# The ELU step between layers (class Elu and its two callers): both ReLU halves moved from the vector engine to the scalar engine

A Trainium2 kernel in raw Bass, reviewed for correctness before it was run.

## The reference

~~~python
import numpy as np
import jax
import jax.numpy as jnp
def _softmax(x, axis=-1):
    return jax.nn.softmax(x, axis=axis)
def _gelu(x):
    return jax.nn.gelu(x, approximate=True)
def _silu(x):
    return jax.nn.silu(x)
def _sigmoid(x):
    return jax.nn.sigmoid(x)
def _layernorm(x, axis=-1, eps=1e-05):
    m = jnp.mean(x, axis=axis, keepdims=True)
    v = jnp.var(x, axis=axis, keepdims=True)
    return (x - m) / jnp.sqrt(v + eps)
def _scatter_add(tgt, idx, src, axis=0):
    return tgt.at[idx].add(src)
def _segment_sum(src, seg, n):
    return jax.ops.segment_sum(src, seg, n)
kernel_name = 'mk_gnn_preln_d4_gnn_r8_35d8ca'
def setup_inputs(seed: int=0):
    np.random.seed(seed)
    _w = jnp.asarray
    def _rec_inputs():
        import jax
        import jax.numpy as jnp
        _gk = jax.random.key(seed)
        x = -0.0005121 + 1.001 * jax.random.normal(jax.random.fold_in(_gk, 1), (12500, 64), jnp.float32)
        _s = jax.random.randint(jax.random.fold_in(_gk, 2), (100000,), 0, 12500, jnp.int32)
        _d = jax.random.randint(jax.random.fold_in(_gk, 3), (100000,), 0, 12500, jnp.int32)
        _loop = jnp.arange(12500, dtype=jnp.int32)
        src = jnp.concatenate([_s, _d, _loop])
        dst = jnp.concatenate([_d, _s, _loop])
        _o = jnp.argsort(dst, stable=True)
        src = src[_o]
        dst = dst[_o]
        edge_attr_32 = 0.000102155 + 1.00015 * jax.random.normal(jax.random.fold_in(_gk, 13), (212500, 32), jnp.float32)
        return (x, src, dst, edge_attr_32)
    x, src, dst, edge_attr_32 = _rec_inputs()
    def _L0_gnn_setup():
        import jax, jax.numpy as jnp
        import numpy as np
        N, D, H, E = (6250, 64, 4, 100000)
        key = jax.random.key(seed)
        k1, k2, k3, k4, k5 = jax.random.split(key, 5)
        inputs = jax.random.normal(k1, (N, D), dtype=jnp.float32)
        Wh = jax.random.normal(k2, (H, D, D), dtype=jnp.float32) * (1.414 / np.sqrt(D))
        weight = jax.random.normal(k3, (H * D, D), dtype=jnp.float32) * (1.414 / np.sqrt(H * D))
        src = jax.random.randint(k4, (E,), 0, N, dtype=jnp.int64)
        dst = jax.random.randint(k5, (E,), 0, N, dtype=jnp.int64)
        return {'inputs': inputs, 'Wh': Wh, 'weight': weight, 'src': src, 'dst': dst}
    _L0_gnn_all = _L0_gnn_setup()
    _L0_gnn_in = {k: v for k, v in _L0_gnn_all.items() if k in ('Wh', 'weight')}
    del _L0_gnn_all
    def _L1_gnn_setup():
        import jax, jax.numpy as jnp
        import numpy as np
        N, E, D = (12500, 200000, 64)
        key = jax.random.key(seed)
        k1, k2, k3, k4 = jax.random.split(key, 4)
        x = jax.random.normal(k1, (N, D), dtype=jnp.float32)
        edge_index = jax.random.randint(k2, (2, E), 0, N, dtype=jnp.int64)
        W = jax.random.normal(k3, (D, 2 * D), dtype=jnp.float32) * 0.05
        b = jax.random.normal(k4, (D,), dtype=jnp.float32) * 0.05
        return {'x': x, 'edge_index': edge_index, 'W': W, 'b': b}
    _L1_gnn_all = _L1_gnn_setup()
    _L1_gnn_in = {k: v for k, v in _L1_gnn_all.items() if k in ('W', 'b')}
    del _L1_gnn_all
    def _L2_gnn_setup():
        import jax, jax.numpy as jnp
        import numpy as np
        N, E = (6250, 80000)
        IN_DIM, HID, OUT_DIM, HEADS = (64, 128, 64, 8)
        HC = HID // HEADS
        def _p(k, shape, fan_in):
            return jax.random.normal(k, shape, jnp.float32) / np.float32(np.sqrt(fan_in))
        def add_self_loops(ei, n):
            loop = jnp.arange(n, dtype=ei.dtype)
            return jnp.concatenate([ei, jnp.stack([loop, loop])], axis=1)
        def gat_conv(x, ei, W, a_src, a_dst, b, heads, out_ch):
            n = x.shape[0]
            h = (x @ W).reshape(n, heads, out_ch)
            alpha_src = jnp.sum(h * a_src, axis=-1)
            alpha_dst = jnp.sum(h * a_dst, axis=-1)
            src, dst = (ei[0], ei[1])
            e = jax.nn.leaky_relu(alpha_src[src] + alpha_dst[dst], 0.2)
            m = jax.ops.segment_max(e, dst, num_segments=n)
            ex = jnp.exp(e - m[dst])
            s = jax.ops.segment_sum(ex, dst, num_segments=n)
            alpha = ex / (s[dst] + 1e-16)
            out = jax.ops.segment_sum(alpha[:, :, None] * h[src], dst, num_segments=n)
            return out.reshape(n, heads * out_ch) + b
        key = jax.random.key(seed)
        ks = jax.random.split(key, 20)
        x = jax.random.normal(ks[0], (N, IN_DIM), jnp.float32)
        edge_index = jax.random.randint(ks[1], (2, E), 0, N, dtype=jnp.int64)
        return {'x': x, 'edge_index': edge_index, 'W1': _p(ks[2], (IN_DIM, HEADS * HC), IN_DIM), 'as1': _p(ks[3], (HEADS, HC), HC), 'ad1': _p(ks[4], (HEADS, HC), HC), 'b1': jnp.zeros((HEADS * HC,), jnp.float32), 'W2': _p(ks[5], (HID, HEADS * HC), HID), 'as2': _p(ks[6], (HEADS, HC), HC), 'ad2': _p(ks[7], (HEADS, HC), HC), 'b2': jnp.zeros((HEADS * HC,), jnp.float32), 'W3': _p(ks[8], (HID, OUT_DIM), HID), 'as3': _p(ks[9], (1, OUT_DIM), OUT_DIM), 'ad3': _p(ks[10], (1, OUT_DIM), OUT_DIM), 'b3': jnp.zeros((OUT_DIM,), jnp.float32), 'Wp': _p(ks[11], (OUT_DIM, OUT_DIM), OUT_DIM), 'bp': jnp.zeros((OUT_DIM,), jnp.float32)}
    _L2_gnn_all = _L2_gnn_setup()
    _L2_gnn_in = {k: v for k, v in _L2_gnn_all.items() if k in ('W1', 'as1', 'ad1', 'b1', 'W2', 'as2', 'ad2', 'b2', 'W3', 'as3', 'ad3', 'b3', 'Wp', 'bp')}
    del _L2_gnn_all
    def _L3_gnn_setup():
        import jax, jax.numpy as jnp
        import numpy as np
        N_NODES = 12500
        N_EDGES = 125000
        N_GRAPHS = 64
        D_X = 64
        D_EDGE = 32
        H1, O1 = (128, 64)
        H2, O2 = (128, 64)
        key = jax.random.key(seed)
        ks = jax.random.split(key, 16)
        s = 0.05
        return {'x': jax.random.normal(ks[0], (N_NODES, D_X), jnp.float32), 'edge_index': jax.random.randint(ks[1], (2, N_EDGES), 0, N_NODES, jnp.int32), 'edge_attr': jax.random.normal(ks[2], (N_EDGES, D_EDGE), jnp.float32), 'u': jax.random.normal(ks[3], (N_GRAPHS,), jnp.float32), 'batch': jax.random.randint(ks[4], (N_NODES,), 0, N_GRAPHS, jnp.int32), 'W1a': jax.random.normal(ks[5], (D_X + D_EDGE, H1), jnp.float32) * s, 'b1a': jnp.zeros((H1,), jnp.float32), 'W1b': jax.random.normal(ks[6], (H1, H1), jnp.float32) * s, 'b1b': jnp.zeros((H1,), jnp.float32), 'W1c': jax.random.normal(ks[7], (H1, O1), jnp.float32) * s, 'b1c': jnp.zeros((O1,), jnp.float32), 'W2a': jax.random.normal(ks[8], (D_X + O1 + 1, H2), jnp.float32) * s, 'b2a': jnp.zeros((H2,), jnp.float32), 'W2b': jax.random.normal(ks[9], (H2, O2), jnp.float32) * s, 'b2b': jnp.zeros((O2,), jnp.float32)}
    _L3_gnn_all = _L3_gnn_setup()
    _L3_gnn_in = {k: v for k, v in _L3_gnn_all.items() if k in ('u', 'W1a', 'b1a', 'W1b', 'b1b', 'W1c', 'b1c', 'W2a', 'b2a', 'W2b', 'b2b')}
    del _L3_gnn_all
    return {'x': x, 'src': src, 'dst': dst, 'edge_attr_32': edge_attr_32, 'L0_gnn_Wh': _L0_gnn_in['Wh'], 'L0_gnn_weight': _L0_gnn_in['weight'], 'L1_gnn_W': _L1_gnn_in['W'], 'L1_gnn_b': _L1_gnn_in['b'], 'L2_gnn_W1': _L2_gnn_in['W1'], 'L2_gnn_as1': _L2_gnn_in['as1'], 'L2_gnn_ad1': _L2_gnn_in['ad1'], 'L2_gnn_b1': _L2_gnn_in['b1'], 'L2_gnn_W2': _L2_gnn_in['W2'], 'L2_gnn_as2': _L2_gnn_in['as2'], 'L2_gnn_ad2': _L2_gnn_in['ad2'], 'L2_gnn_b2': _L2_gnn_in['b2'], 'L2_gnn_W3': _L2_gnn_in['W3'], 'L2_gnn_as3': _L2_gnn_in['as3'], 'L2_gnn_ad3': _L2_gnn_in['ad3'], 'L2_gnn_b3': _L2_gnn_in['b3'], 'L2_gnn_Wp': _L2_gnn_in['Wp'], 'L2_gnn_bp': _L2_gnn_in['bp'], 'L3_gnn_u': _L3_gnn_in['u'], 'L3_gnn_W1a': _L3_gnn_in['W1a'], 'L3_gnn_b1a': _L3_gnn_in['b1a'], 'L3_gnn_W1b': _L3_gnn_in['W1b'], 'L3_gnn_b1b': _L3_gnn_in['b1b'], 'L3_gnn_W1c': _L3_gnn_in['W1c'], 'L3_gnn_b1c': _L3_gnn_in['b1c'], 'L3_gnn_W2a': _L3_gnn_in['W2a'], 'L3_gnn_b2a': _L3_gnn_in['b2a'], 'L3_gnn_W2b': _L3_gnn_in['W2b'], 'L3_gnn_b2b': _L3_gnn_in['b2b']}
def reference(x, src, dst, edge_attr_32, L0_gnn_Wh, L0_gnn_weight, L1_gnn_W, L1_gnn_b, L2_gnn_W1, L2_gnn_as1, L2_gnn_ad1, L2_gnn_b1, L2_gnn_W2, L2_gnn_as2, L2_gnn_ad2, L2_gnn_b2, L2_gnn_W3, L2_gnn_as3, L2_gnn_ad3, L2_gnn_b3, L2_gnn_Wp, L2_gnn_bp, L3_gnn_u, L3_gnn_W1a, L3_gnn_b1a, L3_gnn_W1b, L3_gnn_b1b, L3_gnn_W1c, L3_gnn_b1c, L3_gnn_W2a, L3_gnn_b2a, L3_gnn_W2b, L3_gnn_b2b):
    import jax
    import jax.numpy as jnp
    def _L0_gnn_ref(inputs, Wh, weight, src, dst):
        import jax, jax.numpy as jnp
        import numpy as np
        N, D, H, E = (6250, 64, 4, 100000)
        n, d = inputs.shape
        h = inputs
        a = jnp.einsum('nd,hde->nhe', h, Wh)
        scores = jnp.sum(a * h[:, None, :], axis=-1) / jnp.sqrt(jnp.asarray(d, h.dtype))
        attn = jax.nn.softmax(scores, axis=0)
        msg = h[src][:, None, :] * attn[src][:, :, None]
        neigh = jax.ops.segment_sum(msg, dst, num_segments=n)
        out = neigh.reshape(n, -1) @ weight
        return jax.nn.elu(out)
    def _L1_gnn_ref(x, edge_index, W, b):
        import jax, jax.numpy as jnp
        import numpy as np
        N, E, D = (12500, 200000, 64)
        row, col = (edge_index[0], edge_index[1])
        msg = jax.nn.relu(jnp.concatenate([x[row], x[col]], axis=-1) @ W.T + b)
        agg = jax.ops.segment_sum(msg, row, num_segments=x.shape[0])
        out = jax.nn.relu(jnp.concatenate([x, agg], axis=-1) @ W.T + b)
        return out
    def _L2_gnn_ref(x, edge_index, W1, as1, ad1, b1, W2, as2, ad2, b2, W3, as3, ad3, b3, Wp, bp):
        import jax, jax.numpy as jnp
        import numpy as np
        N, E = (6250, 80000)
        IN_DIM, HID, OUT_DIM, HEADS = (64, 128, 64, 8)
        HC = HID // HEADS
        def _p(k, shape, fan_in):
            return jax.random.normal(k, shape, jnp.float32) / np.float32(np.sqrt(fan_in))
        def add_self_loops(ei, n):
            loop = jnp.arange(n, dtype=ei.dtype)
            return jnp.concatenate([ei, jnp.stack([loop, loop])], axis=1)
        def gat_conv(x, ei, W, a_src, a_dst, b, heads, out_ch):
            n = x.shape[0]
            h = (x @ W).reshape(n, heads, out_ch)
            alpha_src = jnp.sum(h * a_src, axis=-1)
            alpha_dst = jnp.sum(h * a_dst, axis=-1)
            src, dst = (ei[0], ei[1])
            e = jax.nn.leaky_relu(alpha_src[src] + alpha_dst[dst], 0.2)
            m = jax.ops.segment_max(e, dst, num_segments=n)
            ex = jnp.exp(e - m[dst])
            s = jax.ops.segment_sum(ex, dst, num_segments=n)
            alpha = ex / (s[dst] + 1e-16)
            out = jax.ops.segment_sum(alpha[:, :, None] * h[src], dst, num_segments=n)
            return out.reshape(n, heads * out_ch) + b
        n = x.shape[0]
        ei = add_self_loops(edge_index, n)
        h = gat_conv(x, ei, W1, as1, ad1, b1, HEADS, HC)
        h = jax.nn.elu(h)
        h = gat_conv(h, ei, W2, as2, ad2, b2, HEADS, HC)
        h = jax.nn.elu(h)
        h = gat_conv(h, ei, W3, as3, ad3, b3, 1, OUT_DIM)
        h = h @ Wp + bp
        nrm = jnp.linalg.norm(h, axis=-1, keepdims=True)
        return h / jnp.maximum(nrm, 1e-12)
    def _L3_gnn_ref(x, edge_index, edge_attr, u, batch, W1a, b1a, W1b, b1b, W1c, b1c, W2a, b2a, W2b, b2b):
        import jax, jax.numpy as jnp
        import numpy as np
        N_NODES = 12500
        N_EDGES = 125000
        N_GRAPHS = 64
        D_X = 64
        D_EDGE = 32
        H1, O1 = (128, 64)
        H2, O2 = (128, 64)
        sender, receiver = (edge_index[0], edge_index[1])
        agg = jnp.concatenate([x[sender], edge_attr], axis=1)
        h = jax.nn.relu(agg @ W1a + b1a)
        h = jax.nn.relu(h @ W1b + b1b)
        upd = h @ W1c + b1c
        n = x.shape[0]
        sums = jax.ops.segment_sum(upd, receiver, num_segments=n)
        cnt = jax.ops.segment_sum(jnp.ones((upd.shape[0], 1), upd.dtype), receiver, num_segments=n)
        out = sums / jnp.maximum(cnt, 1.0)
        u_col = u.reshape(-1, 1)
        agg2 = jnp.concatenate([x, out, u_col[batch]], axis=1)
        h2 = jax.nn.relu(agg2 @ W2a + b2a)
        return h2 @ W2b + b2b
    edge_index = jnp.stack([src, dst])
    batch0 = jnp.zeros((12500,), jnp.int32)
    h = jnp.maximum(_layernorm(x, axis=-1), 0.0)
    x = x + _L0_gnn_ref(h, L0_gnn_Wh, L0_gnn_weight, src, dst)
    h = jnp.maximum(_layernorm(x, axis=-1), 0.0)
    x = x + _L1_gnn_ref(h, edge_index, L1_gnn_W, L1_gnn_b)
    h = jnp.maximum(_layernorm(x, axis=-1), 0.0)
    x = x + _L2_gnn_ref(h, edge_index, L2_gnn_W1, L2_gnn_as1, L2_gnn_ad1, L2_gnn_b1, L2_gnn_W2, L2_gnn_as2, L2_gnn_ad2, L2_gnn_b2, L2_gnn_W3, L2_gnn_as3, L2_gnn_ad3, L2_gnn_b3, L2_gnn_Wp, L2_gnn_bp)
    h = jnp.maximum(_layernorm(x, axis=-1), 0.0)
    x = x + _L3_gnn_ref(h, edge_index, edge_attr_32, L3_gnn_u, batch0, L3_gnn_W1a, L3_gnn_b1a, L3_gnn_W1b, L3_gnn_b1b, L3_gnn_W1c, L3_gnn_b1c, L3_gnn_W2a, L3_gnn_b2a, L3_gnn_W2b, L3_gnn_b2b)
    return x
_drawn_inputs = setup_inputs
def setup_inputs(seed=0):
    import zlib
    import numpy as np
    out = dict(_drawn_inputs(seed))
    spreads = {'L2_gnn_b1': (0.0, 2.0),
     'L2_gnn_b2': (0.0, 2.0),
     'L2_gnn_b3': (0.0, 2.0),
     'L2_gnn_bp': (0.0, 2.0),
     'L3_gnn_b1a': (0.0, 0.8),
     'L3_gnn_b1b': (0.0, 2.0),
     'L3_gnn_b1c': (0.0, 2.0),
     'L3_gnn_b2a': (0.0, 2.0),
     'L3_gnn_b2b': (0.0, 0.8)}
    factors = {'edge_attr_32': 8.0,
     'L0_gnn_Wh': 33.954,
     'L0_gnn_weight': 33.672,
     'L2_gnn_as1': 200.0,
     'L2_gnn_ad1': 200.0,
     'L2_gnn_as2': 200.0,
     'L2_gnn_ad2': 200.0,
     'L2_gnn_as3': 200.0,
     'L2_gnn_ad3': 200.0,
     'L3_gnn_u': 35.688,
     'L3_gnn_W1a': 8.0,
     'L3_gnn_W1b': 8.0,
     'L3_gnn_W1c': 7.139,
     'L1_gnn_b': 2.918,
     'L2_gnn_W1': 64.0,
     'L2_gnn_W2': 45.682,
     'L2_gnn_W3': 36.463,
     'L2_gnn_Wp': 21.196}
    for name, (base, spread) in spreads.items():
        noise = np.random.default_rng([zlib.crc32(name.encode()), seed]).standard_normal(out[name].shape)
        drawn = base * np.exp(spread * noise) if base else spread * noise
        out[name] = jnp.asarray(drawn.astype(out[name].dtype))
    for name, factor in factors.items():
        out[name] = (out[name] * factor).astype(out[name].dtype)
    return out
~~~

## The kernel before

This version passed the check below.

Parts that the change does not touch are left out, as marked.

~~~python
from contextlib import ExitStack
import numpy as np
import concourse.bass as bass
from concourse import mybir
F32 = mybir.dt.float32
BF16 = mybir.dt.bfloat16
I32 = mybir.dt.int32
ALU = mybir.AluOpType
ACT = mybir.ActivationFunctionType
AX = mybir.AxisListType
P = 128
N = 12500
E = 212500
D = 64
DE = 32
NT = -(-N // P)
NP = NT * P
GT = 16
GROUP = GT * P
NG = -(-E // (4 * GROUP)) * 4
IT = NG // 2
T = NG * GT
EP = T * P
TB = T // P
HEADS, CH = 8, 16
H0 = 4
BIG = 1.0e38
SKIP = 1 << 20
EPS = 1e-5
RMAX, RADD = bass.bass_isa.ReduceOp.max, bass.bass_isa.ReduceOp.add
QT = 4
QUADS = GT // QT
BANK = 512
CHUNK = NT // 7
CHUNKS = [slice(t, t + CHUNK) for t in range(0, NT, CHUNK)]
G4 = range(4)
B2 = range(2)
TURNS = NG // len(G4)
REAL = [min(GT, max(0, -(-E // P) - ((TURNS - 1) * len(G4) + k) * GT)) for k in G4]
# ... lines 40 to 51 left out
class Phase:
# ... lines 53 to 57 left out
    def sb(self, name, shape, dt=F32):
        return self.stack.enter_context(self.nc.sbuf_tensor(f"{self.name}_{name}", shape, dt))
    def ps(self, name, shape, dt=F32):
        return self.stack.enter_context(self.nc.psum_tensor(f"{self.name}_{name}", shape, dt))
    def sem(self, name):
        s = self.nc.alloc_semaphore(f"{self.name}_{name}")
        self.sems.append(s)
        return s
    def prime(self):
        self.primes += 1
        return self.nc.dram_tensor(f"{self.name}_prime{self.primes}", (16, 1), F32, kind="Internal").ap()
# ... lines 69 to 124 left out
class Kernel:
# ... lines 126 to 128 left out
    def sb(self, name, shape, dt=F32):
        return self.top.enter_context(self.nc.sbuf_tensor(name, shape, dt))
    def dram(self, name, shape, dt=F32):
        return self.nc.dram_tensor(name, shape, dt, kind="Internal").ap()
    def constants(self):
# ... lines 134 to 152 left out
        self.attr_copied = self.nc.alloc_semaphore("attr_copied")
# ... lines 154 to 239 left out
    def first_pass(self, table, out, last):
        ph = Phase(self.nc, "e0")
        U = len(G4) * QUADS
# ... lines 243 to 552 left out
    def sort(self):
# ... lines 554 to 574 left out
        U = 2 * GT
# ... lines 576 to 605 left out
        def vector(e):
# ... lines 607 to 619 left out
            def place(it, k):
# ... lines 621 to 627 left out
                e.wait_ge(numbers.sem, numbers.at(it, 5 * k + 4))
                e.tensor_tensor(dest[k][:, :], dest[k][:, :], tmp[k][:, 0], ALU.bitwise_or).then_inc(numbers.sem, 1)
                e.wait_ge(numbers.sem, numbers.at(it, 5 * k + 5))
                e.tensor_tensor(dest[k][:, :], dest[k][:, :], tmp[k][:, 1], ALU.bitwise_or).then_inc(placed.sem, 1)
            with e.Fori(0, IT) as it:
                for k in B2:
# ... lines 634 to 687 left out
        def scalar(e):
# ... lines 689 to 695 left out
            def distance(it, s):
                e.wait_ge(bcast.sem, bcast.at(it, s + 1))
                e.wait_ge(hotted_t.sem, hotted_t.at(it, s - 1))
                e.activation(dist[s % 2][:, :], ps_hi[s % 2][:, 0:P], ACT.Abs, scale=-1.0, bias=self.iota_part[:, :]).then_inc(bc_seen.sem, 1)
            def one_hot_t(it, s):
                e.wait_ge(bc_seen.sem, bc_seen.at(it, s + 1))
                e.wait_ge(looked.sem, looked.at(it, s - 1))
                e.activation(hot_t[s % 2][:, :], dist[s % 2][:, :], ACT.Relu, scale=-1.0, bias=one[:, :]).then_inc(hotted_t.sem, 1)
            with e.Fori(0, IT) as it:
                for s in range(U):
# ... lines 706 to 732 left out
    def sort_rows(self):
        ph = Phase(self.nc, "sort1")
        n4 = len(G4)
        U = n4 * QUADS
        OCT = GT // 2
# ... lines 738 to 860 left out
        def vector(e):
# ... lines 862 to 865 left out
            e.memset(before[:, 0:QT - 1, :], 1.0).then_inc(ready, 1)
            e.tensor_copy(before[:, QT - 1, :], self.below[:, :]).then_inc(ready, 1)
            e.wait_ge(ready, 3)
            stepped(e, (4, next_numbered), (3, dve_hot), (2, dve_rank), (0, dve_base))
# ... lines 870 to 912 left out
        def act_hot(e, it, q):
# ... lines 914 to 919 left out
            e.wait_ge(updated.sem, updated.at(it, q - 3))
            e.activation(hot_hi[q % 4][:, :, :], dist_h[q % 2][:, :, :], ACT.Relu, scale=-1.0, bias=one[:, :]).then_inc(hotted_hi.sem, 1)
        def act_hot_t(e, it, q):
            e.wait_ge(bcast.sem, bcast.at(it, q + 1))
            e.activation(dist[q % 2][:, :, :], ps_hi[q % 2][:, :, :], ACT.Abs, scale=-1.0, bias=self.iota_part[:, :]).then_inc(bc_seen.sem, 1)
            e.wait_ge(bc_seen.sem, bc_seen.at(it, q + 1))
            e.wait_ge(looked.sem, looked.at(it, q - 3))
            e.activation(hot_t[q % 4][:, :, :], dist[q % 2][:, :, :], ACT.Relu, scale=-1.0, bias=one[:, :]).then_inc(hotted_t.sem, 1)
        def act_table(e, it, q):
            e.wait_ge(updated.sem, updated.at(it, q + 1))
# ... lines 930 to 974 left out
    def carried_pass(self, values, out, last):
# ... lines 976 to 981 left out
        U = n4 * QUADS
        CUTS = 8
# ... lines 984 to 1079 left out
        def vector(e):
# ... lines 1081 to 1089 left out
            def even_rests(it, q):
                if q % 2 == 0:
# ... lines 1092 to 1094 left out
                    e.scalar_tensor_tensor(rest[q % 4][:, :, :], rows[k][:, tiles, 1:], 0.0, cut[q % CUTS][:, 0],
                                           ALU.max, ALU.subtract).then_inc(less_even.sem, 1)
            e.wait_ge(group_in, 16)
            e.tensor_copy(self.group_key[:, 1, :], group_f[:, :]).then_inc(group_known, 1)
# ... lines 1099 to 1103 left out
        def scalar(e):
            def first_part(it, q):
# ... lines 1106 to 1108 left out
                if q % 2:
                    e.wait_ge(cut_3.sem, cut_3.at(it, q + 1 - n4))
                    e.activation(rest[q % 4][:, :, :], rows[k][:, tiles, 1:], ACT.Relu).then_inc(relued.sem, 1)
                e.activation(cut[q % CUTS][:, 0], rows[k][:, tiles, 1:], ACT.Relu).then_inc(cut_1.sem, 1)
            def second_part(it, q):
                less = less_odd if q % 2 else less_even
# ... lines 1115 to 1140 left out
    def gat_pass(self, name, table, out, last, values, heads, ch):
        ph = Phase(self.nc, name)
        U = len(G4) * QUADS
        HF = heads * ch
        FG, FO = HF + heads, HF + 2 * heads
# ... lines 1146 to 1153 left out
        PW = 256 if FG > P else P
# ... lines 1155 to 1165 left out
        W = GT * heads
# ... lines 1167 to 1271 left out
        def pe_stage(e, it, new, mid, old):
# ... lines 1273 to 1289 left out
            if mid is not None:
                e.wait_ge(topped.sem, topped.at(it, mid + 1))
                e.transpose(up[mid % 2][:, 0, :], top[:, :], self.ident[:, :]).then_inc(top_down.sem, 1)
                e.wait_ge(exped.sem, exped.at(it, mid + 1))
                e.wait_ge(message.sem, message.at(it, mid - 1))
                e.transpose(down[mid % 2][:, :], ex[:, :], self.ident[:, :]).then_inc(ex_down.sem, 1)
            sums(3)
        def dve_stage(e, it, new, mid, old):
# ... lines 1298 to 1301 left out
            if mid is not None:
# ... lines 1303 to 1309 left out
                e.wait_ge(added.sem, added.at(it, mid + 1))
                e.scalar_tensor_tensor(score[0:W, :], total[0:W, :], 0.2, total[0:W, :], ALU.mult, ALU.max).then_inc(leaked.sem, 1)
                e.wait_ge(leaked.sem, leaked.at(it, mid + 1))
                e.wait_ge(masked.sem, masked.at(it, mid + 1))
                e.tensor_tensor_scan(run[0:W, :], m[0:W, 0:P], score[0:W, :], 0.0, ALU.add, ALU.max).then_inc(scanned.sem, 1)
                e.wait_ge(scanned.sem, scanned.at(it, mid + 1))
                e.wait_ge(ex_down.sem, ex_down.at(it, mid))
                e.tensor_tensor_scan(top[0:W, ::-1], m[0:W, P:0:-1], run[0:W, ::-1], 0.0, ALU.add, ALU.max).then_inc(topped.sem, 1)
                e.wait_ge(topped.sem, topped.at(it, mid + 1))
                e.tensor_tensor(less[0:W, :], score[0:W, :], top[0:W, :], ALU.subtract).then_inc(lessened.sem, 1)
# ... lines 1320 to 1335 left out
        def act_stage(e, it, new, mid, old):
# ... lines 1337 to 1347 left out
            if mid is not None:
                e.wait_ge(lessened.sem, lessened.at(it, mid + 1))
                e.wait_ge(ex_down.sem, ex_down.at(it, mid))
                e.activation(ex[0:W, :], less[0:W, :], ACT.Exp).then_inc(exped.sem, 1)
                e.wait_ge(top_down.sem, top_down.at(it, mid + 1))
                e.wait_ge(stored[mid % 2].sem, stored[mid % 2].at(it, mid // 2))
# ... lines 1354 to 1373 left out
        def vector(e):
# ... lines 1375 to 1379 left out
            e.memset(top[:, :], 0.0).then_inc(edges, 1)
            e.memset(ex[:, :], 0.0).then_inc(edges, 1)
            e.wait_ge(edges, 6)
            staged(e, dve_stage)
# ... lines 1384 to 1396 left out
    def attr_pass(self, name, table, out, last, weights, own_weights):
        ph = Phase(self.nc, name)
        n4, H = len(G4), 2 * D
        U = n4 * QUADS
# ... lines 1401 to 1490 left out
        def dve_own(e, b):
            n = own_quads[b].stop - own_quads[b].start
            e.wait_ge(own_made, b + 1)
            e.tensor_copy(self.feat[:, own_quads[b], :], ps_second[b % 2][:, 0:n, :]).then_inc(own_read, 1)
        def pe_attr(e, it, q):
            k, tiles = at(q)
# ... lines 1497 to 1526 left out
        def dve_message(e, it, q):
            k, tiles = at(q)
            e.wait_ge(second.sem, second.at(it, q + 1))
            e.tensor_scalar(got[k % n4][:, tiles, :], ps_second[q % 2][:, :, :], 0.0, None, ALU.max).then_inc(message.sem, 1)
        def act_attr(e, it, q):
            e.wait_ge(attr_up.sem, attr_up.at(it, q + 1))
            e.wait_ge(first.sem, first.at(it, q - 3))
            e.activation(attr_t[q % 4][:, :], ps_at[q % 2][:, 0:P], ACT.Copy).then_inc(attr_down.sem, 1)
        def act_relu(e, it, q):
            e.wait_ge(first.sem, first.at(it, q + 1))
            e.wait_ge(second.sem, second.at(it, q - 3))
            e.activation(h_t[q % 4][:, :, :], ps_first[q % 2][:, :, :], ACT.Relu, bias=bias_a[:, :]).then_inc(relued.sem, 1)
        def act_equal(e, it, q):
            k, tiles = at(q)
# ... lines 1541 to 1583 left out
        def vector(e):
            e.sem_inc(message.sem, message.ahead)
            e.memset(self.feat[:, :, D:D + 1], 1.0).then_inc(widened, 1)
            e.tensor_scalar(self.feat[:, :, D + 1], self.count[:, 0, :], 1.0, None, ALU.min).then_inc(widened, 1)
            e.wait_ge(folded, 2)
            e.tensor_copy(w_own[D:K2, :], ps_sum[0][D:K2, 0, :]).then_inc(folds_read, 1)
# ... lines 1590 to 1611 left out
    def finish_sums(self, name, s, out, last, FO, heads=0):
        HF = FO - 2 * heads
# ... lines 1614 to 1623 left out
        NQ = len(quads)
        if heads:
            H = slice(0, heads)
# ... lines 1627 to 1640 left out
        F = HF if heads else FO
# ... lines 1642 to 1657 left out
        def tensor(e):
            e.wait_ge(loaded, 16)
            n = 0
            for to, cols, f in ins:
                for b0, m in quads:
                    if n >= NQ:
                        e.wait_ge(kept, n - NQ + 1)
                    for i in range(m):
                        last_i = e.transpose(ps[n % NQ][0:f, i, :], rows[:, b0 + i, cols], self.ident[:, :])
                    last_i.then_inc(turned, 1)
                    n += 1
            if heads:
# ... lines 1670 to 1673 left out
                e.wait_ge(kept, ups)
                e.wait_ge(exped, 2)
                e.wait_ge(picked, 3)
                for j, (t0, w) in enumerate(spans):
# ... lines 1678 to 1688 left out
            for b0, m in quads:
                for i in range(m):
                    last_i = e.transpose(ps[b0 // QT][:, i, 0:F], run[0:F, (b0 + i) * P:(b0 + i + 1) * P], self.ident[0:F, 0:F])
                last_i.then_inc(turned, 1)
        def scalar(e):
            n = 0
            for to, cols, f in ins:
                for b0, m in quads:
                    n += 1
                    e.wait_ge(turned, n)
                    e.activation(to[0:f, b0 * P:(b0 + m) * P], ps[(n - 1) % NQ][0:f, 0:m, :].rearrange("p a b -> p (a b)"), ACT.Copy).then_inc(kept, 1)
            if heads:
                e.wait_ge(less, 1)
                e.activation(scale[:, :], scale[:, :], ACT.Exp).then_inc(exped, 1)
                e.wait_ge(less, 2)
                e.activation(decay[:, :], decay[:, :], ACT.Exp).then_inc(exped, 1)
                e.wait_ge(m_up, 1)
                e.activation(rows[:, :, HF + heads:FO], small[0], ACT.Copy).then_inc(m_in, 1)
# ... lines 1707 to 1709 left out
            for b0, m in quads:
                n += 1
                e.wait_ge(turned, n)
                e.activation(rows[:, b0:b0 + m, 0:F], ps[b0 // QT][:, 0:m, 0:F], ACT.Copy).then_inc(kept, 1)
        def vector(e):
# ... lines 1715 to 1732 left out
            e.wait_ge(kept, NQ)
            e.tensor_tensor_scan(m_run[:, 1:T + 1], neg[:, :], m_t[:, :], 0.0, ALU.add, ALU.max).then_inc(maxed, 1)
            e.wait_ge(maxed, 1)
            e.tensor_tensor(scale[:, :], m_t[:, :], m_run[:, 1:T + 1], ALU.subtract).then_inc(less, 1)
            e.tensor_tensor(decay[:, :], m_run[:, 0:T], neg[:, :], ALU.add).then_inc(ve, 1)
            e.wait_ge(ve, c(1))
            e.tensor_tensor(decay[:, :], decay[:, :], m_run[:, 1:T + 1], ALU.subtract).then_inc(less, 1)
            e.wait_ge(exped, 1)
            e.wait_ge(kept, 2 * NQ)
            e.tensor_tensor(s_t[:, :], s_t[:, :], scale[:, :], ALU.mult).then_inc(ve, 1)
            e.wait_ge(ve, c(1))
            e.wait_ge(exped, 2)
            e.tensor_tensor_scan(s_run[:, 1:T + 1], decay[:, :], s_t[:, :], 0.0, ALU.mult, ALU.add).then_inc(summed, 1)
            for j, (t0, w) in enumerate(spans):
# ... lines 1747 to 1759 left out
    def block0(self):
# ... lines 1761 to 1764 left out
        PAIRS = NT // 2
# ... lines 1766 to 1786 left out
        DUALS = -(-CHUNK // 4)
# ... lines 1788 to 1819 left out
        def tensor(e):
            e.wait_ge(wh_in, 32)
            for j in range(n_chunks):
                norm.ready(e, j)
                for v in B2:
# ... lines 1825 to 1827 left out
                    for i, b in enumerate(range(pairs.start, pairs.stop)):
                        last = e.transpose(ps_t[u % 2][:, i, :], h[:, 2 * b:2 * b + 2, :].rearrange("p t c -> p (t c)"), self.ident[:, :])
                    last.then_inc(turned, 1)
                for d in range(DUALS):
                    g, t0, m = dual(j, d)
# ... lines 1833 to 1858 left out
        def in_order(e):
# ... lines 1860 to 1864 left out
            e.wait_ge(ve, 3)
            e.tensor_reduce(any_p[:, :], falls[:, :], AX.X, ALU.max).then_inc(found, 1)
        def vector(e):
            e.wait_ge(x_in[0], 16)
# ... lines 1869 to 1885 left out
        def scalar(e):
            def keep(j, v):
                u, pairs = turn(j, v)
                e.wait_ge(turned, u + 1)
                e.activation(h_t[:, pairs, :], ps_t[u % 2][:, 0:pairs.stop - pairs.start, :], ACT.Copy).then_inc(kept, 1)
            norm.scalar(e, 0)
# ... lines 1892 to 1922 left out
        def vector(e):
            c = Count()
            e.wait_ge(real, 1)
            e.tensor_reduce(top[:, :], att[:, :, :].rearrange("p t h -> p h t"), AX.X, ALU.max).then_inc(topped, 1)
            e.wait_ge(top_done, 1)
            e.tensor_tensor(att[:, :, :], att[:, :, :], across(top_all[:, :], NT), ALU.subtract).then_inc(less, 1)
            e.wait_ge(exped, 1)
            e.reduce_sum(total[:, :], att[:, :, :].rearrange("p t h -> p h t"), axis=AX.X).then_inc(totaled, 1)
            e.wait_ge(total_done, 1)
# ... lines 1932 to 1950 left out
        def scalar(e):
            e.wait_ge(less, 1)
            e.activation(att[:, :, :], att[:, :, :], ACT.Exp, scale=float(D) ** -0.5).then_inc(exped, 1)
        def tensor(e):
            e.wait_ge(wo_in, 32)
# ... lines 1956 to 1978 left out
    def close0_open1(self, out):
# ... lines 1980 to 2022 left out
            e.tensor_copy(p3[:, :, 0], q).then_inc(lin.out, 1)
            e.tensor_tensor(own_n, ps[:, :, 0:D], across(bias[:, :], n), ALU.add).then_inc(lin.out, 1)
            e.wait_ge(lin.out, base + 1)
            e.tensor_tensor(r[:, 0], q, p3[:, :, 0], ALU.subtract).then_inc(lin.out, 1)
            e.wait_ge(lin.out, base + 2)
            e.tensor_copy(m3[:, :, 0], own_n).then_inc(lin.out, 1)
            e.wait_ge(lin.out, base + 3)
            e.tensor_copy(p3[:, :, 1], r[:, 0]).then_inc(lin.out, 1)
            e.wait_ge(lin.out, base + 4)
            e.tensor_tensor(ro[:, 0], own_n, m3[:, :, 0], ALU.subtract).then_inc(lin.out, 1)
            e.wait_ge(lin.out, base + 5)
            e.tensor_tensor(r[:, 1], r[:, 0], p3[:, :, 1], ALU.subtract).then_inc(lin.out, 1)
            e.wait_ge(lin.out, base + 6)
            e.tensor_copy(m3[:, :, 1], ro[:, 0]).then_inc(lin.out, 1)
            e.wait_ge(lin.out, base + 7)
            e.tensor_copy(p3[:, :, 2], r[:, 1]).then_inc(lin.out, 1)
            e.wait_ge(lin.out, base + 8)
            e.tensor_tensor(ro[:, 1], ro[:, 0], m3[:, :, 1], ALU.subtract).then_inc(lin.out, 1)
            e.wait_ge(lin.out, base + 10)
            e.tensor_copy(m3[:, :, 2], ro[:, 1]).then_inc(lin.out, 1)
        def vector(e):
            collect.vector(e)
            e.wait_ge(w_in, 48)
            def join(j):
                ts = CHUNKS[j]
                collect.ready(e, ts)
                elu.vector(e, agg[:, ts, :], ex[:, :, :])
                e.tensor_tensor(self.x[:, ts, :], self.x[:, ts, :], agg[:, ts, :], ALU.add).then_inc(added, 1)
                e.wait_ge(added, j + 1)
            for j in range(len(CHUNKS) + 1):
                if j < len(CHUNKS):
                    join(j)
                if j:
                    lin.vector(e, j - 1, split)
                if j < len(CHUNKS):
                    norm.vector(e, j)
        def scalar(e):
            for j in range(len(CHUNKS) + 1):
                if j < len(CHUNKS):
                    elu.scalar(e, ex[:, :, :])
                if j:
                    lin.scalar(e, j - 1)
                if j < len(CHUNKS):
                    norm.scalar(e, j)
        ph.run(sync=sync, gpsimd=gpsimd, tensor=tensor, vector=vector, scalar=scalar)
    def block1(self):
        self.sort_rows()
        ins = self.ins
        values = self.values1
        out, last = self.dram("out1", (EP + T, D)), self.dram("last1", (2, T, D))
        self.carried_pass(values, out, last)
        self.finish_sums("f1", 1, out, last, D)
        n_chunks = len(CHUNKS)
        ph = Phase(self.nc, "b1c")
        agg = self.feat[:, :, 0:D]
        own = self.feat[:, :, D:2 * D]
        w2 = ph.sb("w", [D, D])
        hid = [ph.sb(f"hid{k}", [P, CHUNK, HEADS * CH + HEADS]) for k in B2]
        collect = Collect(self, ph, agg, 1, out)
        norm = LayerNormChunk(self, ph)
        w2_in, joined = ph.sem("w_in"), ph.sem("joined")
        lin2 = ChunkLinear(self, ph, "lin2", agg, w2[:, :], D, 2, lambda e, j: collect.ready(e, CHUNKS[j]))
        opened = GatOpen(self, ph, 1, HEADS, CH, D, lambda j: hid[j % 2][:, :, :], norm.ready, ring=2)
        def sync(e):
            e.dma_start(w2[:, :], ins["L1_gnn_W"][:, D:2 * D].rearrange("o i -> i o")).then_inc(w2_in, 16)
            opened.sync(e)
        def gpsimd(e):
            collect.gpsimd(e)
            opened.gpsimd(e)
        def tensor(e):
            e.wait_ge(w2_in, 16)
            opened.tensor(e)
            in_steps(lambda j: lin2.tensor(e, j), lambda j: opened.lin.tensor(e, j))
        def join(e, i, ts, n, ps):
            o, x = own[:, ts, :], self.x[:, ts, :]
            e.tensor_tensor(o, ps[:, :, :], o, ALU.add).then_inc(lin2.out, 1)
            e.wait_ge(lin2.out, 2 * i + 1)
            e.scalar_tensor_tensor(x, o, 0.0, x, ALU.max, ALU.add).then_inc(lin2.out, 1)
        def vector(e):
            opened.clear(e)
# ... lines 2103 to 2120 left out
    def gat_layer(self, n, heads, ch, table, own):
        HF = heads * ch
        FG, FO = HF + heads, HF + 2 * heads
# ... lines 2124 to 2127 left out
    def gat_next(self, n, heads, ch, tables, out, next_heads, next_ch, after=None):
        ins = self.ins
        HF = heads * ch
        FG = next_heads * next_ch + next_heads
        ph = Phase(self.nc, f"g{n}c")
        close = GatClose(self, ph, heads, ch, *tables, out, ins[f"L2_gnn_b{n}"], ring=2)
        elu = Elu(ph)
        closed = ph.sem("closed")
        opened = GatOpen(self, ph, n + 1, next_heads, next_ch, HF, lambda j: close.agg[:, CHUNKS[j], 0:FG],
                         lambda e, j: e.wait_ge(closed, j + 1), after=after)
        n_chunks = len(CHUNKS)
        def sync(e):
            opened.sync_weights(e)
            close.sync_first(e)
            for j in range(n_chunks):
                if j + close.ring < n_chunks:
                    close.sync_rows(e, j + close.ring)
                opened.sync_store(e, j)
            opened.sync_end(e)
        def gpsimd(e):
            close.collect.gpsimd(e)
            opened.gpsimd(e)
        def tensor(e):
            opened.tensor(e)
            in_steps(lambda j: None, lambda j: opened.lin.tensor(e, j))
        def vector(e):
            opened.clear(e)
            close.collect.vector(e)
            if after is not None:
                opened.join_weights(e)
            for j in range(n_chunks + 1):
                if j < n_chunks:
                    close.vector(e, j)
                    elu.vector(e, self.feat[:, CHUNKS[j], 0:HF], close.merge.f[:, :, :])
                    e.sem_inc(closed, 1)
                if j:
                    opened.vector(e, j - 1)
        def scalar(e):
            for j in range(n_chunks + 1):
                if j < n_chunks:
                    close.merge.scalar(e)
                if j:
                    opened.lin.scalar(e, j - 1)
                if j < n_chunks:
                    elu.scalar(e, close.merge.f[:, :, :])
        ph.run(sync=sync, gpsimd=gpsimd, tensor=tensor, vector=vector, scalar=scalar)
        return opened.table, opened.own
    def block23(self):
        ins = self.ins
        H = 2 * D
        tables = self.gat_tables
        for n, heads, ch, after in ((1, HEADS, CH, None), (2, 1, D, ins["L2_gnn_Wp"])):
            out_g = self.gat_layer(n, HEADS, CH, *tables)
            tables = self.gat_next(n, HEADS, CH, tables, out_g, heads, ch, after)
        rows_g, own = tables
        out_g = self.gat_layer(3, 1, D, rows_g, own)
        table = self.dram("table3", (NP, H))
        kept = Phase(self.nc, "w3")
        w_attr = kept.sb("w_attr", [P, QT, H])
        w_mid = kept.sb("w_mid", [H, H])
        b_rows = kept.sb("b_rows", [3, QT, H], BF16)
        one_rows = kept.sb("one_rows", [3, P], BF16)
        bias_a = kept.sb("bias_a", [H, 1])
        w_own = kept.sb("w_own", [D + 2, H])
        w_right = kept.sb("w_right", [D + 2, H])
        w_left = kept.sb("w_left", [D + 2, D + 2])
        w_c_t = kept.sb("w_c_t", [D, H])
        w_join = kept.sb("w_join", [H, H])
        w_e, bias_e = kept.sb("w_e", [H, D]), kept.sb("bias_e", [P, D])
        ph = Phase(self.nc, "g3c")
        close = GatClose(self, ph, 1, D, rows_g, own, out_g, ins["L2_gnn_bp"])
        norm = LayerNormChunk(self, ph)
        w_p, bias_3 = ph.sb("w_p", [D, D]), ph.sb("bias_3", [D, 1])
        ps_bias = ph.ps("ps_bias", [P, BANK])
        w_a = ph.sb("w_a", [D, H])
        sq = ph.sb("sq", [P, CHUNK, D])
        length, root, inv, err = (ph.sb(k, [P, CHUNK]) for k in ("length", "root", "inv_l", "err"))
        hid = [ph.sb(f"hid_a{k}", [P, CHUNK, H]) for k in B2]
        b = ph.sb("b", [3, H])
        cut = ph.sb("cut", [3, 3, H], BF16)
        left = ph.sb("left", [3, 2, H])
        sel = ph.sb("sel", [3, 3, H])
        closed, ve, squared, measured, rooted, scaled, weights_in, bias_made, w3_cleared, w3_in, w3_ve, w2_in = (
            ph.sem(k) for k in ("closed", "ve_l", "squared", "measured", "rooted", "scaled", "weights_in", "bias_made",
# ... lines 2212 to 2248 left out
        def vector(e):
# ... lines 2250 to 2277 left out
            for j, ts in enumerate(CHUNKS):
# ... lines 2279 to 2282 left out
                e.wait_ge(ve, c(1))
                e.tensor_scalar(length[:, :], length[:, :], 1e-24, None, ALU.max).then_inc(measured, 1)
                e.wait_ge(rooted, j + 1)
                inverse_root(e, ve, c, inv[:, :], root[:, :], length[:, :], err[:, :])
# ... lines 2287 to 2339 left out
        def vector(e):
            collect.vector(e)
            e.tensor_scalar(share[:, :], self.count[:, 0, :], 1.0, None, ALU.max).then_inc(counted, 1)
            e.wait_ge(counted, 1)
            e.reciprocal(share[:, :], share[:, :]).then_inc(counted, 1)
# ... lines 2345 to 2350 left out
class Linear:
# ... lines 2352 to 2359 left out
    def tensor(self, e):
        def turn(b):
# ... lines 2362 to 2366 left out
            for i, t in enumerate(range(ts.start, ts.stop)):
                last = e.transpose(self.ps_t[b % 2][0:self.K, i, :], self.src[:, t, :], self.ident[:, :])
            last.then_inc(self.turned, 1)
        turn(0)
        for b, ts in enumerate(self.batches):
# ... lines 2372 to 2379 left out
    def scalar(self, e):
        for b, ts in enumerate(self.batches):
            n = ts.stop - ts.start
            e.wait_ge(self.turned, b + 1)
            if b >= 2:
                e.wait_ge(self.made, b - 1)
# ... lines 2386 to 2396 left out
class ChunkLinear:
# ... lines 2398 to 2414 left out
    def tensor(self, e, j):
        def turn(b, ts):
            if b >= self.n_t:
                e.wait_ge(self.kept, b - self.n_t + 1)
            for i, t in enumerate(range(ts.start, ts.stop)):
                last = e.transpose(self.ps_t[b % self.n_t][0:self.K, i, :], self.src[:, t, :], self.ident[:, :])
            last.then_inc(self.turned, 1)
        todo = list(self.batches(j))
        self.ready(e, j)
# ... lines 2424 to 2436 left out
    def scalar(self, e, j, some=slice(0, None)):
        for b, ts in list(self.batches(j))[some]:
            n = ts.stop - ts.start
            e.wait_ge(self.turned, b + 1)
            if b >= self.n_t:
                e.wait_ge(self.made, b - self.n_t + 1)
# ... lines 2443 to 2465 left out
class LayerNormChunk:
# ... lines 2467 to 2485 left out
    def variance(self, e, j):
# ... lines 2487 to 2490 left out
        e.tensor_scalar(self.var[:, :], self.var[:, :], 1.0 / D, EPS, ALU.mult, ALU.add).then_inc(self.spread, 1)
    def scale(self, e, j):
        ts, c = CHUNKS[j], self.c
        h, cen = self.h[:, ts, :], self.kn.feat[:, ts, D:2 * D]
        e.wait_ge(self.rooted, j + 1)
        inverse_root(e, self.ve, c, self.inv[:, :], self.root[:, :], self.var[:, :], self.err[:, :])
        e.scalar_tensor_tensor(h, cen, 0.0, over(self.inv[:, :], D), ALU.max, ALU.mult).then_inc(self.done, 1)
        e.wait_ge(self.done, j + 1)
    def scalar(self, e, j):
        self.square(e, j)
        self.square_root(e, j)
    def square(self, e, j):
        ts = CHUNKS[j]
        e.wait_ge(self.centred, j + 1)
        e.activation(self.h[:, ts, :], self.kn.feat[:, ts, D:2 * D], ACT.Square).then_inc(self.squared, 1)
    def square_root(self, e, j):
        e.wait_ge(self.spread, j + 1)
        e.activation(self.root[:, :], self.var[:, :], ACT.Sqrt).then_inc(self.rooted, 1)
    def ready(self, e, j):
        e.wait_ge(self.done, j + 1)
class LayerNorm:
    def __init__(self, kn, ph):
        self.x, self.h, self.cen = kn.x, kn.feat[:, :, 0:D], kn.feat[:, :, D:2 * D]
        self.mean, self.var, self.root, self.inv, self.err = (ph.sb(k, [P, NT]) for k in ("mean", "var", "root", "inv", "err"))
        self.ve, self.centred, self.squared, self.spread, self.rooted, self.done = (
            ph.sem(f"norm_{k}") for k in ("ve", "centred", "squared", "spread", "rooted", "done"))
    def vector(self, e):
        c = Count()
        e.reduce_sum(self.mean[:, :], self.x[:, :, :], axis=AX.X).then_inc(self.ve, 1)
        e.wait_ge(self.ve, c(1))
        e.tensor_scalar(self.mean[:, :], self.mean[:, :], 1.0 / D, None, ALU.mult).then_inc(self.ve, 1)
        e.wait_ge(self.ve, c(1))
        e.tensor_tensor(self.cen, self.x[:, :, :], over(self.mean[:, :], D), ALU.subtract).then_inc(self.centred, 1)
        e.wait_ge(self.squared, 1)
        e.reduce_sum(self.var[:, :], self.h, axis=AX.X).then_inc(self.ve, 1)
        e.wait_ge(self.ve, c(1))
        e.tensor_scalar(self.var[:, :], self.var[:, :], 1.0 / D, EPS, ALU.mult, ALU.add).then_inc(self.spread, 1)
        e.wait_ge(self.rooted, 1)
        inverse_root(e, self.ve, c, self.inv[:, :], self.root[:, :], self.var[:, :], self.err[:, :])
        e.scalar_tensor_tensor(self.h, self.cen, 0.0, over(self.inv[:, :], D), ALU.max, ALU.mult).then_inc(self.done, 1)
        e.wait_ge(self.done, 1)
    def scalar(self, e):
        e.wait_ge(self.centred, 1)
        e.activation(self.h, self.cen, ACT.Square).then_inc(self.squared, 1)
        e.wait_ge(self.spread, 1)
        e.activation(self.root[:, :], self.var[:, :], ACT.Sqrt).then_inc(self.rooted, 1)
class Elu:
    def __init__(self, ph):
        self.ve, self.below, self.exped = (ph.sem(f"elu_{k}") for k in ("ve", "below", "exped"))
        self.c, self.calls, self.turns = Count(), Count(), Count()
    def vector(self, e, a, tmp):
        n = self.calls(1)
        e.tensor_scalar(tmp, a, 0.0, None, ALU.min).then_inc(self.below, 1)
        e.wait_ge(self.exped, n)
        e.tensor_scalar(tmp, tmp, -1.0, None, ALU.add).then_inc(self.ve, 1)
        e.wait_ge(self.ve, self.c(1))
        e.scalar_tensor_tensor(a, a, 0.0, tmp, ALU.max, ALU.add).then_inc(self.ve, 1)
        e.wait_ge(self.ve, self.c(1))
    def scalar(self, e, tmp):
        n = self.turns(1)
        e.wait_ge(self.below, n)
        e.activation(tmp, tmp, ACT.Exp).then_inc(self.exped, 1)
class Merge:
    def __init__(self, ph, n, heads, ch):
        self.heads, self.ch = heads, ch
        self.top, self.ea, self.eb, self.sb = (ph.sb(f"mg_{k}", [P, n, heads]) for k in ("m", "a", "b", "s"))
        self.f = ph.sb("mg_f", [P, n, heads * ch])
        self.ve, self.below, self.exped = (ph.sem(f"mg_{k}") for k in ("ve", "below", "exped"))
        self.c, self.calls, self.turns = Count(), Count(), Count()
    def vector(self, e, to, acc, s, m, rows_in=None):
        heads, ch, ve, c = self.heads, self.ch, self.ve, self.c
        HF = heads * ch
        to_acc, to_s, to_m = to[:, :, 0:HF], to[:, :, HF:HF + heads], to[:, :, HF + heads:HF + 2 * heads]
        top, ea, eb, sb, f = self.top[:, :, :], self.ea[:, :, :], self.eb[:, :, :], self.sb[:, :, :], self.f[:, :, :]
        n = self.calls(1)
        e.tensor_tensor(top, to_m, m, ALU.max).then_inc(ve, 1)
        e.wait_ge(ve, c(1))
        e.tensor_tensor(ea, to_m, top, ALU.subtract).then_inc(self.below, 1)
        e.tensor_tensor(eb, m, top, ALU.subtract).then_inc(self.below, 1)
        if rows_in:
            rows_in()
        e.wait_ge(self.exped, 2 * n)
        e.tensor_tensor(by_head(to_acc, heads), by_head(to_acc, heads), over(ea, ch), ALU.mult).then_inc(ve, 1)
        e.tensor_tensor(by_head(f, heads), by_head(acc, heads), over(eb, ch), ALU.mult).then_inc(ve, 1)
        e.tensor_tensor(to_s, to_s, ea, ALU.mult).then_inc(ve, 1)
        if s is None:
            e.tensor_copy(sb, eb).then_inc(ve, 1)
        else:
            e.tensor_tensor(sb, s, eb, ALU.mult).then_inc(ve, 1)
        e.tensor_copy(to_m, top).then_inc(ve, 1)
        e.wait_ge(ve, c(5))
        e.tensor_tensor(to_acc, to_acc, f, ALU.add).then_inc(ve, 1)
        e.tensor_tensor(to_s, to_s, sb, ALU.add).then_inc(ve, 1)
        e.wait_ge(ve, c(2))
    def scalar(self, e):
        n = self.turns(1)
        e.wait_ge(self.below, 2 * n)
        e.activation(self.ea[:, :, :], self.ea[:, :, :], ACT.Exp).then_inc(self.exped, 1)
        e.activation(self.eb[:, :, :], self.eb[:, :, :], ACT.Exp).then_inc(self.exped, 1)
class GatClose:
    def __init__(self, kn, ph, heads, ch, table, own, out, bias_row, ring=2):
        self.kn, self.heads, self.ch, self.HF, self.table, self.own, self.ring = kn, heads, ch, heads * ch, table, own, ring
        HF, FG, FO = self.HF, self.HF + heads, self.HF + 2 * heads
# ... lines 2594 to 2619 left out
    def vector(self, e, j):
        ts, heads, ch, HF, ve, c = CHUNKS[j], self.heads, self.ch, self.HF, self.ve, self.c
        FG = HF + heads
# ... lines 2623 to 2629 left out
        e.wait_ge(ve, c(1))
        e.scalar_tensor_tensor(e_own, e_own, 0.2, e_own, ALU.mult, ALU.max).then_inc(ve, 1)
        e.wait_ge(ve, c(1))
        self.merge.vector(e, a, own_h[:, :, 0:HF], None, e_own)
# ... lines 2634 to 2642 left out
class Collect:
    def __init__(self, kn, ph, to, s, out, m_from=None):
        self.to, self.end_row, self.out = to, kn.end_row[:, s, :], out
        FO = to.shape[2]
# ... lines 2647 to 2705 left out
class GatOpen:
    def __init__(self, kn, ph, n, heads, ch, K, hid, ready, ring=None, after=None):
        self.ins, self.n, self.heads, self.HF, self.K, self.hid, self.ring, self.after = kn.ins, n, heads, heads * ch, K, hid, ring, after
        HF, FG = self.HF, self.HF + heads
# ... lines 2710 to 2762 left out
    def vector(self, e, j):
        heads, HF, out = self.heads, self.HF, self.lin.out
        FG = HF + heads
# ... lines 2766 to 2817 left out
def kernel(**inputs):
# ... lines 2819 to 2822 left out
    ins = {k[3:]: nc.dram_tensor(k, v.shape, mybir.dt.from_np(v.dtype), kind="ExternalInput").ap() for k, v in arrays.items()}
    out = nc.dram_tensor("x_out", (NP, D), F32, kind="ExternalOutput").ap()
# ... lines 2825 to 2828 left out
~~~

## The change

The ELU of a chunk is rearranged so that the vector engine does one pass over the data instead of three. The scalar engine computes relu(-a) into the temporary, takes exp of its negation in place, and rectifies the chunk itself in place. The vector engine then joins the two with a single `(tmp - 1) + a`. Four semaphores (`given`, `turned`, `kept`, `exped`) replace the old `below`/`exped` pair, and both callers now pass the chunk to `elu.scalar` as well.

~~~diff
--- before.py
+++ after.py
@@ -2058,9 +2058,9 @@
                     norm.vector(e, j)
         def scalar(e):
             for j in range(len(CHUNKS) + 1):
                 if j < len(CHUNKS):
-                    elu.scalar(e, ex[:, :, :])
+                    elu.scalar(e, agg[:, CHUNKS[j], :], ex[:, :, :])
                 if j:
                     lin.scalar(e, j - 1)
                 if j < len(CHUNKS):
                     norm.scalar(e, j)
@@ -2168,9 +2168,9 @@
                     close.merge.scalar(e)
                 if j:
                     opened.lin.scalar(e, j - 1)
                 if j < n_chunks:
-                    elu.scalar(e, close.merge.f[:, :, :])
+                    elu.scalar(e, self.feat[:, CHUNKS[j], 0:HF], close.merge.f[:, :, :])
         ph.run(sync=sync, gpsimd=gpsimd, tensor=tensor, vector=vector, scalar=scalar)
         return opened.table, opened.own
     def block23(self):
         ins = self.ins
@@ -2535,22 +2535,24 @@
         e.wait_ge(self.spread, 1)
         e.activation(self.root[:, :], self.var[:, :], ACT.Sqrt).then_inc(self.rooted, 1)
 class Elu:
     def __init__(self, ph):
-        self.ve, self.below, self.exped = (ph.sem(f"elu_{k}") for k in ("ve", "below", "exped"))
+        self.ve, self.given, self.turned, self.kept, self.exped = (ph.sem(f"elu_{k}") for k in ("ve", "given", "turned", "kept", "exped"))
         self.c, self.calls, self.turns = Count(), Count(), Count()
     def vector(self, e, a, tmp):
         n = self.calls(1)
-        e.tensor_scalar(tmp, a, 0.0, None, ALU.min).then_inc(self.below, 1)
+        e.sem_inc(self.given, 1)
+        e.wait_ge(self.kept, n)
         e.wait_ge(self.exped, n)
-        e.tensor_scalar(tmp, tmp, -1.0, None, ALU.add).then_inc(self.ve, 1)
+        e.scalar_tensor_tensor(a, tmp, -1.0, a, ALU.add, ALU.add).then_inc(self.ve, 1)
         e.wait_ge(self.ve, self.c(1))
-        e.scalar_tensor_tensor(a, a, 0.0, tmp, ALU.max, ALU.add).then_inc(self.ve, 1)
-        e.wait_ge(self.ve, self.c(1))
-    def scalar(self, e, tmp):
+    def scalar(self, e, a, tmp):
         n = self.turns(1)
-        e.wait_ge(self.below, n)
-        e.activation(tmp, tmp, ACT.Exp).then_inc(self.exped, 1)
+        e.wait_ge(self.given, n)
+        e.activation(tmp, a, ACT.Relu, scale=-1.0).then_inc(self.turned, 1)
+        e.wait_ge(self.turned, n)
+        e.activation(tmp, tmp, ACT.Exp, scale=-1.0).then_inc(self.exped, 1)
+        e.activation(a, a, ACT.Relu).then_inc(self.kept, 1)
 class Merge:
     def __init__(self, ph, n, heads, ch):
         self.heads, self.ch = heads, ch
         self.top, self.ea, self.eb, self.sb = (ph.sb(f"mg_{k}", [P, n, heads]) for k in ("m", "a", "b", "s"))
~~~

## The check

The check is the build for the chip, then a run in the instruction-level simulator with its race detector on. The run must end, and the outputs must be finite and agree with the reference within bounds. The ways it can end:

A. it passes
B. a data race: two accesses to the same memory (SBUF, PSUM or DRAM) that nothing orders, a PSUM bank conflict among them
C. a semaphore race: a wait that different increments can meet, or an increment or clear that is not ordered with a wait and can change what the wait sees
D. deadlock or hang: instructions wait on each other for ever, whether the build finds the cycle, the simulator stops, or the run times out
E. NaN or inf turns up in an output or on the way
F. wrong values: finite, but they differ from the reference by more than the check allows
G. a read of memory that was never written or still holds another tile's data, or an access out of bounds
H. the build refuses the kernel: no space, an operand or instruction that the hardware rules do not allow, or a check of the builder such as low-precision accumulation
I. the chip stops the program with an error

## The review, before the run

**Handing `a` to the scalar engine.** This place deserves the least trust. The vector engine used to read `a` itself. Now it runs `e.sem_inc(self.given, 1)`, which is a sequencer increment and not a completion signal, so every write of `a` must already have been waited for.
- In `close0_open1` the preceding line is `collect.ready(e, ts)`. Block 1 uses the same method as its sole gate on the tensor engine, so it is a complete wait on any engine. The order then runs from producer to vector wait, to `given`, to the scalar wait.
- In `gat_next` the preceding call is `close.vector(e, j)`, whose last lines are not shown. The old first instruction, `e.tensor_scalar(tmp, a, ...)`, read `a` with no wait of its own. This code waits on nearly every same-engine read after write (`e.wait_ge(ve, c(2))` at the end of `Merge.vector`, for example). The Trainium skill's VectorE page says the drain between vector instructions does not make such a read safe. The wait therefore has to be inside `close.vector`.
- The pattern of a wait followed by `sem_inc` was already in use as `e.sem_inc(closed, 1)`.

**Temporary buffer.** `tmp` is `ex` in one caller and `close.merge.f` in the other.
- `f` is last read by `e.tensor_tensor(to_acc, to_acc, f, ALU.add)`, and `e.wait_ge(ve, c(2))` follows before `given`.
- Across chunks, the vector read of `tmp` is closed by `e.wait_ge(self.ve, self.c(1))`. Only after that does the next `given`, or the next write of `f` in `merge.vector`, occur.

**Order on the scalar engine.** The first activation reads `a` and writes `tmp`, and `e.wait_ge(self.turned, n)` follows. That one wait covers two hazards: the read of `tmp` by Exp, and the overwrite of `a` by the last Relu. Exp and the last Relu touch different buffers and need no order between them. The in-place activations use identical input and output patterns.

**Return to the vector engine.** `e.wait_ge(self.kept, n)` covers the rectified `a` and `e.wait_ge(self.exped, n)` covers `tmp`. Both waits are present, so neither relies on scalar completion order. The in-place write of `a` ends with a wait on `ve` before the add into `self.x` or `sem_inc(closed, 1)`.

**Counts.** NT is 98, CHUNK is 14, and there are 7 chunks. Each call adds 1 to each of `given`, `turned`, `exped`, `kept` and `ve`, so all reach 7 per phase. `n` comes from `calls` on one side and `turns` on the other, each once per chunk. `ve` now gains one per call and `c(1)` is called once. Each semaphore has a single incrementing engine, so no wait can be met by a foreign increment.

**Deadlock.** The per-chunk order of calls is unchanged: `merge.scalar`, `lin.scalar(j-1)`, `elu.scalar(j)` against `close.vector(j)`, `elu.vector(j)`, `opened.vector(j-1)`. The vector engine already waited on `exped` at this point, so no new cross-engine edge closes a cycle. The `turned` wait is on the engine's own earlier instruction.

**Other readers of `a`.** The scalar engine writes only chunk `j`, while the linear layer's transposes and outputs work on chunk `j-1`. Consumers of chunk `j` still wait on `closed`, or on what follows `added`.

**Names, shapes, callers.** `agg`, `HF` and `self.feat` are in scope of the scalar closures. The slices match the ones given to `elu.vector`. Both visible callers are updated. Two more semaphores in each such phase is a small cost.

**Operand rules.** Relu with `scale=-1.0`, and Exp with a scale and no bias, both occur elsewhere in the kernel. `scalar_tensor_tensor` with add and add is ordinary, and all operands start at partition 0 in SBUF.

**Numerics.** `-relu(-a)` equals min(a, 0), so Exp never sees a positive argument and cannot overflow. `(tmp - 1) + relu(a)` is the same sum as before. For a > 0 it gives exp(0) - 1 + a, as the old code did.

Chances: A 93%, B 3%, C 1%, D 1%, E 0.5%, F 0.5%, G 0.3%, H 0.5%, I 0.2%.

Forecast: A

## The result

The version passed the check. It also gave the right result on a Trainium2 chip.

## Why

**Hand-over of `a`.** In the old code the vector engine was the first to touch `a`, with `e.tensor_scalar(tmp, a, 0.0, None, ALU.min)`. The scalar engine now reads `a` first, after `e.sem_inc(self.given, 1)`. That increment belongs to no data instruction, so it proves only what the vector engine has already waited for or drained.

In `close0_open1`, `collect.ready(e, ts)` stands before the call. Its body is left out, but the tensor engine in `block1` uses the same method as its gate. In `gat_next`, `close.vector(e, j)` stands before it, and the end of that method is left out. The pass with the race detector on shows that the order was sufficient in both places. Had the last write of `a` in either place lacked a wait, `given` could have gone up while that write was in flight, and Relu would have raced with it.

**Two hazards behind one wait.** `e.activation(tmp, a, ACT.Relu, scale=-1.0)` reads `a` and writes `tmp`. Then `e.wait_ge(self.turned, n)` holds back both later activations. Exp needs the finished `tmp`, and `e.activation(a, a, ACT.Relu)` must not overwrite `a` while the first activation still reads it. Without the wait, no semaphore would order either pair on the scalar engine. That form was not run.

**Return to the vector engine.** The join `e.scalar_tensor_tensor(a, tmp, -1.0, a, ALU.add, ALU.add)` reads two buffers written by two activations. It waits for each: `kept` for `a` and `exped` for `tmp`. Had the author kept only the old wait on `exped`, the in-place Relu, which is issued after Exp, would have had nothing ordering it before the join.

**The wait that stayed.** The old method waited on `ve` twice and the new one waits once, in step with its single increment. The remaining `e.wait_ge(self.ve, self.c(1))` carries three things:
- the add of `agg` into `self.x` in `close0_open1`;
- the bare `e.sem_inc(closed, 1)` in `gat_next`;
- the reuse of `tmp` in the next chunk.

The Trainium skill's PSUM page says that an increment on a sequencer-only instruction is not a completion signal. Dropping this wait would therefore have let `closed` rise before the join had written `a`.

**Counts.** `NT` is 98 and `CHUNK` is 14, so there are seven chunks. Each call raises `given`, `turned`, `exped`, `kept` and `ve` by one. `calls` and `turns` each advance once per chunk, so in call `n` the waits on the first four ask for exactly `n`, and each semaphore has one incrementing engine.

**No new cycle.** For chunk `j` the vector engine raises `given` and then waits. In `gat_next` the scalar engine reaches `elu.scalar` for that chunk after `lin` for chunk `j-1`; in `close0_open1` it reaches it before `lin` for chunk `j-1`. Both orders are as before. The old vector code waited on `exped` at the same point, so `kept` adds a wait for the same scalar call and for no other engine.

**Numbers.** `-relu(-a)` equals `min(a, 0)`, so Exp never receives a positive argument. The join gives `(exp(min(a, 0)) - 1) + max(a, 0)`, the same operations as the old pair of vector instructions.

**What stays open.** The bodies of `collect.ready` and `GatClose.vector` are only partly shown or not shown, so their final waits are inferred from the pass. No timing is shown, so whether the move made the kernel faster is not settled. No run with a wait removed is shown.

## On a chip

A run in the simulator shows one timing, and the Trainium skill's ScalarE page says the chip evaluates Exp from a table of cubics, with an error of up to 187 ULP computed from the tables over [-10,10]. The run on a Trainium2 chip also gave the right result, so neither point broke this kernel there, but one such run does not cover every timing.

## The review in hindsight

The forecast was right. The deciding step was to treat `sem_inc` as "a sequencer increment and not a completion signal" and then to look for the wait in front of it in each caller. The checks of `turned` against both hazards, and of `kept` as well as `exped` before the join, closed the rest.

One step is weaker than its wording. "The wait therefore has to be inside `close.vector`" rests on the old method reading `a` at once and having passed, together with the habits of the surrounding code. That is an inference about lines left out, sound enough to lean on but not a line of code. The same holds for calling `collect.ready` "a complete wait on any engine", which was argued from its use in `block1`. The deadlock paragraph lists the order of calls in `gat_next` alone; in `close0_open1` the scalar engine runs `elu.scalar(j)` before `lin.scalar(j-1)`. The change leaves that order as it was too, so the conclusion stands.

## What to carry to other kernels

When work on a buffer moves from one engine to another, list every ordering that the old engine's program order or own waits supplied, and find the semaphore that now supplies each. A bare `sem_inc` passes on only what its engine has already waited for or drained, so look at the instruction in front of it in every caller. When two instructions on the new engine feed one consumer, check that the consumer waits for both or for the increment on the later one, and that an in-place overwrite waits for earlier readers, with a wait or an explicit drain for those on its own engine.
